# A change to a kernel

A Trainium2 kernel in Tile for eight cores. Each change is traced through the code before it is run; then its result is given, and at the end why.

## The inputs

From the reference program:

~~~python
kernel_name = 'mk_xattn_ffn_d1_seqx_r4_246e97'
~~~

The reference program's inputs, by name, type and shape, before any split over the cores:

~~~text
x: bfloat16 [2, 1024, 256]
ctx_1024: bfloat16 [2, 77, 256]
L0_xattn_Wq: bfloat16 [256, 256]
L0_xattn_bq: bfloat16 [256]
L0_xattn_Wk: bfloat16 [256, 256]
L0_xattn_bk: bfloat16 [256]
L0_ffn_Wr: bfloat16 [256, 8]
L0_ffn_W1: bfloat16 [8, 256, 1024]
L0_ffn_b1: bfloat16 [8, 1024]
L0_ffn_W2: bfloat16 [8, 1024, 256]
L0_ffn_b2: bfloat16 [8, 256]
~~~

## The kernel

This version passes the check below.

~~~python
from concourse import mybir
import concourse.bass as bass
from concourse.libnrt import PhysicalAddress, logical_to_physical_core_id
from concourse.replica_groups import get_dma_mask_from_physical
BF = mybir.dt.bfloat16
F32 = mybir.dt.float32
I16 = mybir.dt.int16
I32 = mybir.dt.int32
U32 = mybir.dt.uint32
PE_, ACT_, DVE_ = mybir.EngineType.PE, mybir.EngineType.Activation, mybir.EngineType.DVE
ALU = mybir.AluOpType
ACTF = mybir.ActivationFunctionType
AX = mybir.AxisListType
NC8 = ("core_a", "core_b", "hbm")
L = 77
C = 56
E = 8
def input_shard_spec():
    return {"x": (None, NC8, None)}
def kernel(tc, ins, outs):
    nc = tc.nc
    x, ctx = ins["x"], ins["ctx_1024"]
    Wq, bq, Wk, bk = (ins["L0_xattn_" + n] for n in ("Wq", "bq", "Wk", "bk"))
    Wr, W1, b1, W2, b2 = (ins["L0_ffn_" + n] for n in ("Wr", "W1", "b1", "W2", "b2"))
    out = outs[0]
    V, S, G, T = nc.vector, nc.scalar, nc.gpsimd, nc.tensor
    groups = [list(range(8))]
    with (
        tc.sbuf_pool(name="sb", bufs=1) as sb,
        tc.psum_pool(name="psy", bufs=1) as psy,
        tc.psum_pool(name="ps", bufs=6) as ps,
    ):
        cnt = [0]
        def sbt(shape, dt, name):
            return sb.tile(shape, dt, name=name)
        def pst(shape, dt=F32):
            cnt[0] += 1
            return ps.tile(shape, dt, tag="ps", name=f"ps{cnt[0]}")
        def scopy(o, i):
            S.activation(o, i, ACTF.Copy)
        ms = tc.manual_schedule()
        ms.__enter__()
        xt = sbt([128, 2, 256], BF, "xt")
        ct = sbt([L, 2, 256], BF, "ct")
        wq = sbt([128, 2, 256], BF, "wq")
        wk = sbt([128, 2, 256], BF, "wk")
        wr = sbt([128, 2, 8], BF, "wr")
        rqk = sbt([4, 128], BF, "rqk")
        rb1 = sbt([64, 128], BF, "rb1")
        b2r = sbt([8, 256], BF, "b2r")
        w1 = sbt([128, E, 2, 1024], BF, "w1")
        w2 = sbt([128, E, 8, 256], BF, "w2")
        nc.sync.dma_start(out=xt[:], in_=x.rearrange("b t d -> t b d"))
        nc.scalar.dma_start(out=wk[:], in_=Wk.rearrange("(k p) d -> p k d", p=128))
        nc.sync.dma_start(out=wq[:], in_=Wq.rearrange("(k p) d -> p k d", p=128))
        nc.scalar.dma_start(out=ct[:], in_=ctx.rearrange("b t d -> t b d"))
        nc.sync.dma_start(out=rqk[0:2, :], in_=bq.rearrange("(k p) -> k p", p=128))
        nc.scalar.dma_start(out=rqk[2:4, :], in_=bk.rearrange("(k p) -> k p", p=128))
        for e in range(E):
            nc.sync.dma_start(out=w1[:, e], in_=W1[e].rearrange("(k p) f -> p k f", p=128))
            nc.sync.dma_start(out=w2[:, e], in_=W2[e].rearrange("(k p) d -> p k d", p=128))
            if e == 1:
                nc.sync.dma_start(out=b2r[:], in_=b2[:, :])
        pid = nc.sync.partition_id()
        ident = sbt([128, 128], BF, "ident")
        ones = sbt([128, 128], BF, "ones")
        zeros = sbt([128, 128], BF, "zeros")
        pw = sbt([128, 2], F32, "pw")
        mean_w = sbt([128, 128], BF, "mean_w")
        eights = sbt([128, 128], BF, "eights")
        w8f = sbt([128, 8], F32, "w8f")
        w8r = sbt([1, 8], BF, "w8r")
        upper8 = sbt([128, 128], BF, "upper8")
        slot = sbt([128, E, C], I16, "slot")
        wrc = sbt([128, 2, 8], F32, "wrc")
        wrh = sbt([128, 2, 2, 9], BF, "wrh")
        V.memset(ones[:], 1.0)
        V.memset(zeros[:], 0.0)
        V.memset(pw[:], -0.5)
        V.memset(mean_w[:], 1.0 / 256)
        V.memset(eights[:], 8.0)
        V.memset(wrh[:, 0, :, 8:9], -1.0 / 256)
        V.memset(wrh[:, 1, :, 8:9], 0.0)
        G.affine_select(out=ident[:], in_=ones[:], compare_op=ALU.is_equal, fill=0.0,
                        base=0, pattern=[[-1, 128]], channel_multiplier=1)
        nc.gpsimd.dma_start(out=wr[:], in_=Wr.rearrange("(k p) e -> p k e", p=128))
        nc.gpsimd.dma_start(out=rb1[:], in_=b1.rearrange("e (k p) -> (e k) p", p=128))
        G.iota(w8f[:], pattern=[[-1, 8]], base=8, channel_multiplier=0,
               allow_small_or_imprecise_dtypes=True)
        G.tensor_copy(w8r[:], w8f[0:1, :])
        G.affine_select(out=upper8[:], in_=eights[:], compare_op=ALU.is_gt, fill=0.0,
                        base=0, pattern=[[1, 128]], channel_multiplier=-1)
        def warm(n):
            pw_ = pst([128, 64])
            for _ in range(n):
                T.matmul(pw_[:], ones[:], ones[:, 0:64], start=True, stop=True)
        fall = [sbt([128, 8, 256], BF, f"fall{b}") for b in range(2)]
        st = sbt([128, 2, 6], F32, "st")
        mv = sbt([128, 2, 2], F32, "mv")
        ve = sbt([128, 2], F32, "ve")
        r1 = sbt([128, 2], F32, "r1")
        xn = sbt([128, 2, 256], BF, "xn")
        xT = sbt([128, 2, 2, 128], BF, "xT")
        A = sbt([128, 2, 256], BF, "A")
        ctxT = sbt([128, 2, 2, L], BF, "ctxT")
        bqk = sbt([128, 4], BF, "bqk")
        b1c = sbt([128, 64], BF, "b1c")
        uv = sbt([128, 4], F32, "uv")
        vb = sbt([128, 2, 128], BF, "vb")
        M = sbt([128, 2, 2, L], BF, "M")
        xnT = sbt([128, 2, 2, 128], BF, "xnT")
        warm(36)
        for b in range(2):
            V.bn_stats(st[:, b], xt[:, b])
        for b in range(2):
            V.bn_aggr(mv[:, b], st[:, b])
        V.tensor_scalar(ve[:], mv[:, :, 1], 1e-5, None, ALU.add)
        G.tensor_tensor(r1[:], ve[:], pw[:], ALU.pow)
        px = pst([128, 2, 2, 128], BF)
        for b in range(2):
            for k in range(2):
                T.transpose(px[:, b, k, :], xt[:, b, k * 128:(k + 1) * 128], ident[:])
        scopy(xT[:], px[:])
        warm(10)
        pas = [None, None]
        for m in (1, 0):
            pas[m] = pst([128, 256])
            for k in range(2):
                T.matmul(pas[m][:], wk[:, k, m * 128:(m + 1) * 128], wq[:, k, :], start=(k == 0), stop=(k == 1))
        V.tensor_scalar(A[:, 1, :], pas[1][:], 1.0 / 32, None, ALU.mult)
        S.activation(A[:, 0, :], pas[0][:], ACTF.Copy, scale=1.0 / 32)
        pr = pst([128, 4], BF)
        T.transpose(pr[:], rqk[:], ident[:4, :4])
        pc = pst([128, 2, 2, L + 1], BF)
        for k in range(2):
            for b in range(2):
                T.transpose(pc[:, k, b, 0:L], ct[:, b, k * 128:(k + 1) * 128], ident[:L, :L])
        scopy(ctxT[:], pc[:, :, :, 0:L])
        pwr = pst([128, 8])
        for k in range(2):
            T.matmul(pwr[:], mean_w[:], wr[:, k, :], start=(k == 0), stop=(k == 1))
        V.tensor_copy(bqk[:], pr[:])
        puv = pst([128, 4])
        for m in range(2):
            for k in range(2):
                T.matmul(puv[:, m:m + 1], wk[:, k, m * 128:(m + 1) * 128], bqk[:, k:k + 1], start=(k == 0), stop=(k == 1))
        for m in range(2):
            for k in range(2):
                T.matmul(puv[:, 2 + m:3 + m], wq[:, k, m * 128:(m + 1) * 128], bqk[:, 2 + k:3 + k], start=(k == 0), stop=(k == 1))
        G.tensor_scalar(xn[:, 1], xt[:, 1], mv[:, 1, 0:1], r1[:, 1:2], ALU.subtract, ALU.mult)
        V.tensor_scalar(xn[:, 0], xt[:, 0], mv[:, 0, 0:1], r1[:, 0:1], ALU.subtract, ALU.mult)
        V.tensor_scalar(uv[:], puv[:], 1.0 / 32, None, ALU.mult)
        V.tensor_tensor(wrc[:], wr[:], pwr[:].unsqueeze(1).to_broadcast([128, 2, 8]), ALU.subtract)
        V.tensor_copy(wrh[:, 0, :, 0:8], wrc[:])
        V.tensor_tensor(wrh[:, 1, :, 0:8], wrc[:], wrh[:, 0, :, 0:8], ALU.subtract)
        G.tensor_copy(vb[:], uv[:, 0:2].unsqueeze(2).to_broadcast([128, 2, 128]))
        warm(4)
        pxn = pst([128, 2, 2, 128], BF)
        for k in range(2):
            T.transpose(pxn[:, 0, k, :], xn[:, 0, k * 128:(k + 1) * 128], ident[:])
        pm = pst([128, 2, 2, L])
        for m in range(2):
            for k in range(2):
                T.matmul(pm[:, m, :, :], A[:, k, m * 128:(m + 1) * 128], ctxT[:, k, :, :], start=(k == 0), stop=(k == 1))
        for k in range(2):
            T.transpose(pxn[:, 1, k, :], xn[:, 1, k * 128:(k + 1) * 128], ident[:])
        S.activation(M[:, 0], pm[:, 0], ACTF.Identity, bias=uv[:, 2:3])
        S.activation(M[:, 1], pm[:, 1], ACTF.Identity, bias=uv[:, 3:4])
        V.tensor_copy(xnT[:], pxn[:])
        G.iota(slot[:], pattern=[[-1, E], [8, C]], base=8, channel_multiplier=0)
        g = sbt([L, 2, 2, 9], BF, "g")
        pg = pst([L, 2, 9])
        for b in range(2):
            for i in range(4):
                k, h_ = i // 2, i % 2
                T.matmul(pg[:, b, :], ctxT[:, k, b, :], wrh[:, h_, k, :], start=(i == 0), stop=(i == 3))
        warm(6)
        psc = pst([128, 2, L])
        for b in range(2):
            for k in range(2):
                T.matmul(psc[:, b], xnT[:, b, k, :], M[:, k, b, :], start=(k == 0), stop=False)
            for k in range(2):
                T.matmul(psc[:, b], vb[:, k, :], ctxT[:, k, b, :], start=False, stop=(k == 1))
        nmx = sbt([128, 2], F32, "nmx")
        Pe = sbt([128, 2, L], F32, "Pe")
        P = sbt([128, 2, L], BF, "P")
        sm = sbt([128, 2], F32, "sm")
        rs = sbt([128, 2], F32, "rs")
        PT = sbt([L, 2, 128], BF, "PT")
        V.tensor_copy(g[:, 0], pg[:])
        V.tensor_reduce(nmx[:], psc[:], AX.X, ALU.max, negate=True)
        V.tensor_tensor(g[:, 1], pg[:], g[:, 0], ALU.subtract)
        for b in range(2):
            S.activation(Pe[:, b], psc[:, b], ACTF.Exp, bias=nmx[:, b:b + 1], accum_out=sm[:, b:b + 1])
        pys = [psy.tile([128, 256], F32, name=f"py{b}") for b in range(2)]
        for b in range(2):
            T.matmul(pys[b][:], ident[:], xt[:, b], start=True, stop=False, skip_group_check=True)
        plg = pst([128, 2, 9])
        T.matmul(plg[:], zeros[:], ones[:, 0:18], start=True, stop=False, skip_group_check=True)
        for b in range(2):
            for i in range(4):
                k, h_ = i // 2, i % 2
                T.matmul(plg[:, b], xT[:, b, k, :], wrh[:, h_, k, :], start=False, stop=False, skip_group_check=True)
        warm(18)
        V.reciprocal(rs[:], sm[:])
        V.tensor_tensor(P[:], Pe[:], rs[:].unsqueeze(2).to_broadcast([128, 2, L]), ALU.mult)
        ppt = pst([L, 2, 128], BF)
        for b in range(2):
            T.transpose(ppt[:, b], P[:, b], ident[:])
        V.tensor_copy(PT[:], ppt[:])
        warm(6)
        for b in range(2):
            for h_ in range(2):
                T.matmul(plg[:, b], PT[:, b], g[:, h_, b, :], start=False, stop=(h_ == 1), skip_group_check=True)
        for b in range(2):
            T.matmul(pys[b][:], PT[:, b], ct[:, b, :], start=False, stop=False, skip_group_check=True)
        warm(20)
        lm = sbt([128, 2], F32, "lm")
        ew = sbt([128, 2, 8], F32, "ew")
        code = sbt([128, 2], F32, "code")
        oh = sbt([128, 2, 8], BF, "oh")
        ohr = sbt([128, 2, 8], F32, "ohr")
        pos = sbt([128, 2], F32, "pos")
        nmu = sbt([128, 2], F32, "nmu")
        mu = sbt([128, 2], F32, "mu")
        nmr = sbt([128, 1], F32, "nmr")
        lg = sbt([128, 2, 8], F32, "lg")
        sq = sbt([128, 256], F32, "sq")
        ssq = sbt([128, 2], F32, "ssq")
        ve2 = sbt([128, 2], F32, "ve2")
        r2 = sbt([128, 2], F32, "r2")
        h = sbt([128, 2, 256], BF, "h")
        nb2 = sbt([128, 2], F32, "nb2")
        el = sbt([128, 2, 8], F32, "el")
        pe = sbt([128, 2], F32, "pe")
        pmx = sbt([128, 2], F32, "pmx")
        ohg = sbt([128, 2, 8], BF, "ohg")
        Sm = sbt([128, 2, E, C], BF, "Sm")
        Sg = sbt([128, 2, E, C], BF, "Sg")
        V.tensor_copy(nmu[:], plg[:, :, 8])
        V.tensor_reduce(lm[:], plg[:, :, 0:8], AX.X, ALU.max)
        for b in range(2):
            S.activation(sq[:], pys[b][:], ACTF.Square, bias=nmu[:, b:b + 1], accum_out=ssq[:, b:b + 1])
        for b in range(2):
            V.scalar_tensor_tensor(ew[:, b], plg[:, b, 0:8], lm[:, b:b + 1], w8f[:], ALU.is_equal, ALU.mult)
        V.tensor_reduce(code[:], ew[:], AX.X, ALU.max)
        V.tensor_tensor(oh[:], w8f[:].unsqueeze(1).to_broadcast([128, 2, 8]),
                        code[:].unsqueeze(2).to_broadcast([128, 2, 8]), ALU.is_equal)
        V.tensor_scalar(mu[:], nmu[:], -1.0, None, ALU.mult)
        V.tensor_copy(lg[:], plg[:, :, 0:8])
        V.tensor_scalar(ve2[:], ssq[:], 1.0 / 256, 1e-5, ALU.mult, ALU.add)
        G.tensor_tensor(r2[:], ve2[:], pw[:], ALU.pow)
        prk = pst([128, 2, 8])
        T.matmul(prk[:], zeros[:], ones[:, 0:16], start=True, stop=False, skip_group_check=True)
        for b in range(2):
            T.matmul(prk[:, b], ones[0:1, :], w8r[:], start=False, stop=False, skip_group_check=True)
        T.matmul(prk[:, 1], eights[:], oh[:, 0], start=False, stop=False, skip_group_check=True)
        for b in range(2):
            T.matmul(prk[:, b], upper8[:], oh[:, b], start=False, stop=True, skip_group_check=True)
        warm(16)
        prb = pst([128, 64], BF)
        T.transpose(prb[:], rb1[:], ident[:64, :64])
        pcnt = pst([128, 8])
        for b in range(2):
            T.matmul(pcnt[:], ones[:], oh[:, b], start=(b == 0), stop=(b == 1))
        warm(24)
        for b in range(2):
            V.tensor_tensor_reduce(ohr[:, b], oh[:, b], prk[:, b], 1.0, 0.0, ALU.mult, ALU.add, pos[:, b:b + 1])
        for b in range(2):
            V.tensor_scalar(Sm[:, b], slot[:], pos[:, b:b + 1], None, ALU.is_equal)
        V.tensor_tensor(nmr[:], nmu[:, 1:2], r2[:, 1:2], ALU.mult)
        S.activation(h[:, 1], pys[1][:], ACTF.Identity, bias=nmr[:], scale=r2[:, 1:2])
        V.tensor_scalar(h[:, 0], pys[0][:], mu[:, 0:1], r2[:, 0:1], ALU.subtract, ALU.mult)
        V.scalar_tensor_tensor(nb2[:], lm[:], -1.0, r2[:], ALU.mult, ALU.mult)
        for b in range(2):
            S.activation(el[:, b], lg[:, b], ACTF.Exp, bias=nb2[:, b:b + 1], scale=r2[:, b:b + 1],
                         accum_out=pe[:, b:b + 1])
        V.tensor_copy(b1c[:], prb[:])
        hs = sbt([128, 2, E, C], BF, "hs")
        pds = {}
        for hf in range(2):
            for k in range(2):
                pd = pst([128, 4, C])
                pds[hf, k] = pd
                for b in range(2):
                    T.matmul(pd[:], h[:, b, k * 128:(k + 1) * 128], Sm[:, b, hf * 4:hf * 4 + 4, :],
                             start=(b == 0), stop=(b == 1))
        for k in range(2):
            V.tensor_copy(hs[:, k, 0:4, :], pds[0, k][:])
        STs = sbt([C, E, 2, 128], BF, "STs")
        ohT = sbt([8, 2, 128], BF, "ohT")
        def build_st(j):
            pt_ = pst([C, 2, 2, 128], BF)
            for i in range(2):
                for b in range(2):
                    T.transpose(pt_[:, i, b, :], Sg[:, b, 2 * j + i, :], ident[:])
            V.tensor_copy(STs[:, 2 * j:2 * j + 2], pt_[:])
        def b2_prep():
            po_ = pst([8, 2, 128], BF)
            for b in range(2):
                T.transpose(po_[:, b, :], ohg[:, b], ident[:])
            V.tensor_copy(ohT[:], po_[:])
        def b2_term():
            for b in range(2):
                T.matmul(pys[b][:], ohT[:, b, :], b2r[:], start=False, stop=False, skip_group_check=True)
        gls = {}
        osb = {}
        def mm1(e):
            gl = sb.tile([128, 8, C], BF, tag="gl", bufs=3, name=f"gl{e}")
            gls[e] = gl
            for hf in range(2):
                p1 = pst([128, 4, C])
                for j in range(4):
                    ft = hf * 4 + j
                    for k in range(2):
                        T.matmul(p1[:, j], w1[:, e, k, ft * 128:(ft + 1) * 128], hs[:, k, e, :],
                                 start=(k == 0), stop=(k == 1))
                z = sb.tile([128, 4, C], BF, tag="z", bufs=4, name=f"z{e}{hf}")
                V.tensor_tensor(z[:], p1[:], b1c[:, e * 8 + hf * 4:e * 8 + hf * 4 + 4].unsqueeze(2).to_broadcast([128, 4, C]), ALU.add)
                S.activation(gl[:, hf * 4:hf * 4 + 4], z[:], ACTF.Gelu)
        def mm2(e):
            p2 = pst([C, 256])
            for ft in range(8):
                T.matmul(p2[:], gls[e][:, ft], w2[:, e, ft, :], start=(ft == 0), stop=(ft == 7))
            o = sb.tile([C, 256], BF, tag="o", bufs=4, name=f"o{e}")
            osb[e] = o
            scopy(o[:], p2[:])
        def comb(e):
            for b in range(2):
                T.matmul(pys[b][:], STs[:, e, b, :], osb[e][:], start=False, stop=(e == E - 1),
                         skip_group_check=True)
        key = sbt([128, 8], F32, "key")
        m8 = sbt([128, 8], F32, "m8")
        i8 = sbt([128, 8], U32, "i8")
        ef = sbt([128, 2], F32, "ef")
        kB = sbt([128, 1], F32, "kB")
        sel = sbt([128, 1], F32, "sel")
        dif = sbt([128, 1], F32, "dif")
        ovd = sbt([128, 2], F32, "ovd")
        ovi = sbt([128, 2], I32, "ovi")
        ovn = sbt([128, 2], I32, "ovn")
        mm1(0)
        V.scalar_tensor_tensor(key[:], pcnt[:], 8.0, w8f[:], ALU.mult, ALU.add)
        V.reciprocal(pmx[:], pe[:])
        for k in range(2):
            V.tensor_copy(hs[:, k, 4:8, :], pds[1, k][:])
        mm1(1)
        for b in range(2):
            V.tensor_scalar(ohg[:, b], oh[:, b], pmx[:, b:b + 1], None, ALU.mult)
            V.tensor_scalar(Sg[:, b], slot[:], pos[:, b:b + 1], pmx[:, b:b + 1], ALU.is_equal, ALU.mult)
        V.max(m8[:], key[:])
        V.max_index(i8[:], m8[:], key[:])
        V.tensor_copy(ef[:], i8[:, 0:2])
        V.tensor_scalar(kB[:], m8[:, 0:1], float(8 * C), None, ALU.subtract)
        V.tensor_tensor(sel[:], kB[:], m8[:, 1:2], ALU.is_gt)
        V.tensor_scalar(ovd[:], ef[:], float(8 * C), None, ALU.subtract)
        V.scalar_tensor_tensor(dif[:], ovd[:, 0:1], float(8 * C), ovd[:, 1:2], ALU.subtract, ALU.subtract)
        V.scalar_tensor_tensor(ovd[:, 1:2], dif[:], sel[:, 0:1], ovd[:, 1:2], ALU.mult, ALU.add)
        V.tensor_tensor(dif[:], ef[:, 0:1], ef[:, 1:2], ALU.subtract)
        V.tensor_copy(ovi[:, 0:1], i8[:, 0:1])
        V.scalar_tensor_tensor(ovi[:, 1:2], dif[:], sel[:, 0:1], ef[:, 1:2], ALU.mult, ALU.add)
        V.tensor_copy(ovn[:, 0:1], m8[:, 0:1])
        V.tensor_tensor(ovn[:, 1:2], kB[:], m8[:, 1:2], ALU.max)
        mm2(0)
        mm1(2)
        mm2(1)
        build_st(0)
        mm1(3)
        b2_prep()
        mm2(2)
        comb(0)
        for e in range(3, E):
            if e + 1 < E:
                mm1(e + 1)
            if e < 6:
                build_st(e - 2)
            if e == 5:
                b2_term()
            mm2(e)
            comb(e - 2)
        comb(E - 2)
        comb(E - 1)
        def overflow(w):
            e = nc.values_load(ovi[0:1, w:w + 1], engines=[PE_, DVE_], min_val=0, max_val=E - 1,
                               skip_runtime_bounds_check_because="an index from max_index over 8 experts")
            pw_ = sb.tile([128, 2], F32, name=f"ov_pos{w}")
            V.tensor_scalar(pw_[:], pos[:], ovd[:, w:w + 1], None, ALU.add)
            s2 = sb.tile([128, 2, C], BF, name=f"ov_s{w}")
            g2 = sb.tile([128, 2, C], BF, name=f"ov_g{w}")
            for b in range(2):
                V.tensor_scalar(s2[:, b], slot[:, 0], pw_[:, b:b + 1], None, ALU.is_equal)
                V.tensor_scalar(g2[:, b], slot[:, 0], pw_[:, b:b + 1], pmx[:, b:b + 1], ALU.is_equal, ALU.mult)
            b1e = sb.tile([128, 8], BF, name=f"ov_b{w}")
            V.tensor_copy(b1e[:], b1c[:].rearrange("p (e f) -> p e f", e=E)[:, bass.ds(e, 1), :].rearrange("p o f -> p (o f)"))
            pd = pst([128, 2, C])
            for k in range(2):
                for b in range(2):
                    T.matmul(pd[:, k], h[:, b, k * 128:(k + 1) * 128], s2[:, b], start=(b == 0), stop=(b == 1))
            hs2 = sb.tile([128, 2, C], BF, name=f"ov_h{w}")
            V.tensor_copy(hs2[:], pd[:])
            pt_ = pst([C, 2, 128], BF)
            for b in range(2):
                T.transpose(pt_[:, b, :], g2[:, b], ident[:])
            st2 = sb.tile([C, 2, 128], BF, name=f"ov_st{w}")
            V.tensor_copy(st2[:], pt_[:])
            gl2 = sb.tile([128, 8, C], BF, name=f"ov_gl{w}")
            z2 = sb.tile([128, 8, C], BF, name=f"ov_z{w}")
            for hf in range(2):
                p1 = pst([128, 4, C])
                for j in range(4):
                    ft = hf * 4 + j
                    for k in range(2):
                        T.matmul(p1[:, j], w1[:, bass.ds(e, 1), k, ft * 128:(ft + 1) * 128].rearrange("p o f -> p (o f)"),
                                 hs2[:, k], start=(k == 0), stop=(k == 1))
                V.tensor_tensor(z2[:, hf * 4:hf * 4 + 4], p1[:],
                                b1e[:, hf * 4:hf * 4 + 4].unsqueeze(2).to_broadcast([128, 4, C]), ALU.add)
                S.activation(gl2[:, hf * 4:hf * 4 + 4], z2[:, hf * 4:hf * 4 + 4], ACTF.Gelu)
            p2 = pst([C, 256])
            for ft in range(8):
                T.matmul(p2[:], gl2[:, ft], w2[:, bass.ds(e, 1), ft, :].rearrange("p o f -> p (o f)"),
                         start=(ft == 0), stop=(ft == 7))
            o2 = sb.tile([C, 256], BF, name=f"ov_o{w}")
            V.tensor_copy(o2[:], p2[:])
            for b in range(2):
                T.matmul(pys[b][:], st2[:, b, :], o2[:], start=False, stop=True, skip_group_check=True)
        why = "a token count"
        n0 = nc.values_load(ovn[0:1, 0:1], engines=[PE_, ACT_, DVE_], min_val=0, max_val=4095,
                            skip_runtime_bounds_check_because=why)
        with tc.If(n0 > 8 * C + 8):
            overflow(0)
            n1 = nc.values_load(ovn[0:1, 1:2], engines=[PE_, ACT_, DVE_], min_val=0, max_val=4095,
                                skip_runtime_bounds_check_because=why)
            with tc.If(n1 > 8 * C + 8):
                overflow(1)
        fins = [sbt([128, 256], BF, f"fin{b}") for b in range(2)]
        V.tensor_copy(fins[0][:], pys[0][:])
        scopy(fins[1][:], pys[1][:])
        ms.__exit__(None, None, None)
        pieces = [(b, slice(q * 64, q * 64 + 64)) for b in range(2) for q in range(2)]
        with tc.collective(replica_groups=groups, shared_outs=[f[:] for f in fall], sems=4) as cc:
            for arm in tc.SwitchCoreId([mybir.EngineType.Pool], n=128):
                rank = arm.logical % 8
                phys = [logical_to_physical_core_id(arm.logical - rank + r, arm.node_id_4) for r in range(8)]
                root = PhysicalAddress.from_phys(phys[0], node_id=arm.pa.node_id)
                for i, (b, q) in enumerate(pieces):
                    cc.remote_dma(
                        fall[b][q, rank], fins[b][q, :], remote_sem=cc.sems[i], pid=root.pnc, routing_id=root.rid,
                        dma_engine_mask=get_dma_mask_from_physical(arm.pa.phys, root.phys))
                if rank == 0:
                    total = sum(get_dma_mask_from_physical(p, root.phys).bit_count() for p in phys)
                    for i, (b, q) in enumerate(pieces):
                        cc.wait_inc(cc.sems[i], total, acquire=[fall[b][q]])
        with tc.If(pid == 0):
            for b, q in pieces:
                nc.sync.dma_start(out=out[b].rearrange("(r t) d -> t r d", t=128)[q], in_=fall[b][q])
~~~

## The check

Each version is built for the chip and then run in the instruction-level simulator with its race detector on. The run must end, and the outputs must be finite and agree with the reference within bounds. A version can fail by a data race, a semaphore race, a deadlock, NaN or inf, wrong values, a read of memory that it has not written, or a refusal by the build. The simulator fills memory that was never written with NaN and refuses most reads of bytes that still belong to an earlier tile. Tile gives a tile its slot at its first write; tiles of one tag take their slots in the order in which the code first writes them, while other ready work may be reordered; a deadlock over slots is found when the kernel is built. The race detector takes semaphore waits and drains, with what follows from them, as order. Queue order serves between TensorE's matmuls and transposes, except in the row-tile case below; on another engine it does not order a compute instruction's write after an earlier compute instruction's read, whatever the distance. It also counts as data races, when nothing orders them, two engines on one PSUM bank and 32-partition quadrant, reads included; two matmuls from different row tiles of one tiling mode into one bank and quadrant; and two Pool instructions in which different Q7 cores both read or both write the same 16 partitions, the cores being counted from each operand's start partition. A wait on an engine's compute instruction covers its earlier compute instructions. Most reads of SBUF or PSUM bytes last written under another tensor's name are refused, padding included.

## Change 1, to the kernel above

~~~diff
--- before.py
+++ after.py
@@ -276,6 +276,34 @@
             S.activation(el[:, b], lg[:, b], ACTF.Exp, bias=nb2[:, b:b + 1], scale=r2[:, b:b + 1],
                          accum_out=pe[:, b:b + 1])
         V.tensor_copy(b1c[:], prb[:])
+        key = sbt([128, 8], F32, "key")
+        m8 = sbt([128, 8], F32, "m8")
+        i8 = sbt([128, 8], U32, "i8")
+        ef = sbt([128, 2], F32, "ef")
+        kB = sbt([128, 1], F32, "kB")
+        sel = sbt([128, 1], F32, "sel")
+        dif = sbt([128, 1], F32, "dif")
+        d2 = sbt([128, 1], F32, "d2")
+        mB = sbt([128, 1], F32, "mB")
+        ovd = sbt([128, 2], F32, "ovd")
+        ovi = sbt([128, 2], I32, "ovi")
+        ovn = sbt([128, 2], I32, "ovn")
+        V.scalar_tensor_tensor(key[:], pcnt[:], 8.0, w8f[:], ALU.mult, ALU.add)
+        V.max(m8[:], key[:])
+        V.max_index(i8[:], m8[:], key[:])
+        G.tensor_copy(ef[:], i8[:, 0:2])
+        V.tensor_scalar(kB[:], m8[:, 0:1], float(8 * C), None, ALU.subtract)
+        V.tensor_tensor(sel[:], kB[:], m8[:, 1:2], ALU.is_gt)
+        V.tensor_tensor(mB[:], kB[:], m8[:, 1:2], ALU.max)
+        G.tensor_scalar(ovd[:], ef[:], float(8 * C), None, ALU.subtract)
+        G.tensor_tensor(dif[:], ef[:, 0:1], ef[:, 1:2], ALU.subtract)
+        G.tensor_scalar(d2[:], dif[:], float(8 * C), sel[:, 0:1], ALU.subtract, ALU.mult)
+        G.tensor_scalar(dif[:], dif[:], sel[:, 0:1], None, ALU.mult)
+        G.tensor_tensor(ovd[:, 1:2], ovd[:, 1:2], d2[:], ALU.add)
+        G.tensor_tensor(ef[:, 1:2], ef[:, 1:2], dif[:], ALU.add)
+        G.tensor_copy(ovi[:], ef[:])
+        G.tensor_copy(ovn[:, 0:1], m8[:, 0:1])
+        G.tensor_copy(ovn[:, 1:2], mB[:])
         hs = sbt([128, 2, E, C], BF, "hs")
         pds = {}
         for hf in range(2):
@@ -329,18 +357,7 @@
             for b in range(2):
                 T.matmul(pys[b][:], STs[:, e, b, :], osb[e][:], start=False, stop=(e == E - 1),
                          skip_group_check=True)
-        key = sbt([128, 8], F32, "key")
-        m8 = sbt([128, 8], F32, "m8")
-        i8 = sbt([128, 8], U32, "i8")
-        ef = sbt([128, 2], F32, "ef")
-        kB = sbt([128, 1], F32, "kB")
-        sel = sbt([128, 1], F32, "sel")
-        dif = sbt([128, 1], F32, "dif")
-        ovd = sbt([128, 2], F32, "ovd")
-        ovi = sbt([128, 2], I32, "ovi")
-        ovn = sbt([128, 2], I32, "ovn")
         mm1(0)
-        V.scalar_tensor_tensor(key[:], pcnt[:], 8.0, w8f[:], ALU.mult, ALU.add)
         V.reciprocal(pmx[:], pe[:])
         for k in range(2):
             V.tensor_copy(hs[:, k, 4:8, :], pds[1, k][:])
@@ -348,19 +365,6 @@
         for b in range(2):
             V.tensor_scalar(ohg[:, b], oh[:, b], pmx[:, b:b + 1], None, ALU.mult)
             V.tensor_scalar(Sg[:, b], slot[:], pos[:, b:b + 1], pmx[:, b:b + 1], ALU.is_equal, ALU.mult)
-        V.max(m8[:], key[:])
-        V.max_index(i8[:], m8[:], key[:])
-        V.tensor_copy(ef[:], i8[:, 0:2])
-        V.tensor_scalar(kB[:], m8[:, 0:1], float(8 * C), None, ALU.subtract)
-        V.tensor_tensor(sel[:], kB[:], m8[:, 1:2], ALU.is_gt)
-        V.tensor_scalar(ovd[:], ef[:], float(8 * C), None, ALU.subtract)
-        V.scalar_tensor_tensor(dif[:], ovd[:, 0:1], float(8 * C), ovd[:, 1:2], ALU.subtract, ALU.subtract)
-        V.scalar_tensor_tensor(ovd[:, 1:2], dif[:], sel[:, 0:1], ovd[:, 1:2], ALU.mult, ALU.add)
-        V.tensor_tensor(dif[:], ef[:, 0:1], ef[:, 1:2], ALU.subtract)
-        V.tensor_copy(ovi[:, 0:1], i8[:, 0:1])
-        V.scalar_tensor_tensor(ovi[:, 1:2], dif[:], sel[:, 0:1], ef[:, 1:2], ALU.mult, ALU.add)
-        V.tensor_copy(ovn[:, 0:1], m8[:, 0:1])
-        V.tensor_tensor(ovn[:, 1:2], kB[:], m8[:, 1:2], ALU.max)
         mm2(0)
         mm1(2)
         mm2(1)
@@ -376,10 +380,14 @@
                 build_st(e - 2)
             if e == 5:
                 b2_term()
-            mm2(e)
+            if e + 1 < E:
+                mm2(e)
             comb(e - 2)
-        comb(E - 2)
-        comb(E - 1)
+        p2 = pst([C, 256])
+        for ft in range(8):
+            T.matmul(p2[:], gls[E - 1][:, ft], w2[:, E - 1, ft, :], start=(ft == 0), stop=(ft == 7))
+            if ft == 3:
+                comb(E - 2)
         def overflow(w):
             e = nc.values_load(ovi[0:1, w:w + 1], engines=[PE_, DVE_], min_val=0, max_val=E - 1,
                                skip_runtime_bounds_check_because="an index from max_index over 8 experts")
@@ -432,6 +440,9 @@
                                 skip_runtime_bounds_check_because=why)
             with tc.If(n1 > 8 * C + 8):
                 overflow(1)
+        osb[E - 1] = sbt([C, 256], BF, "o_last")
+        scopy(osb[E - 1][:], p2[:])
+        comb(E - 1)
         fins = [sbt([128, 256], BF, f"fin{b}") for b in range(2)]
         V.tensor_copy(fins[0][:], pys[0][:])
         scopy(fins[1][:], pys[1][:])
~~~

### Trace

1. The hunks in order.
   - Hunk 1 moves the overflow tiles (`key` to `ovn`) and their arithmetic to just after `V.tensor_copy(b1c[:], prb[:])`. It adds `d2` and `mB` ([128, 1] F32) and puts most of the small arithmetic on Pool.
   - Hunks 2 and 3 delete the old declarations and the old VectorE chain.
   - Hunk 4 skips `mm2(7)` in the loop and writes it out as `p2` (tag `ps`, 6 buffers), with `comb(6)` after its fourth matmul.
   - Hunk 5 puts the copy of `p2` into a new tile `o_last` ([56, 256] BF), and `comb(7)`, after the `tc.If`.

2. Do the moved reads have their writers first? `key` reads `pcnt` and `w8f`. `pcnt` is written by `T.matmul(pcnt[:], ones[:], oh[:, b], ...)` for b = 0, 1, which stands above the new place, and `w8f` by `G.iota` near the top. `m8`, `i8`, `kB`, `sel` and `mB` are each written before they are read. On Pool, `ef` comes from `i8[:, 0:2]`, whose eight columns `V.max_index` fills. `d2` is written whole before `ovd[:, 1:2]` uses it. Every byte has a writer under its own name.

3. Are the values the same? Take e0 and e1 as the two indices, with 8*C = 448.
   - The old code had `dif` = (e0 - 448 - 448) - (e1 - 448) = e0 - e1 - 448, and `ovd1` = sel*dif + e1 - 448.
   - The new code has `ovd` = ef - 448, `dif` = e0 - e1, `d2` = (e0 - e1 - 448)*sel, and `ovd1` = e1 - 448 + d2. These are equal: with sel = 1 both give e0 - 896, with sel = 0 both give e1 - 448.
   - The index was `ovi1` = sel*(e0 - e1) + e1. Now `dif` is multiplied by sel in place and added to `ef[:, 1:2]`, and `ovi` copies both columns.
   - `ovd` reads `ef` before `ef[:, 1:2]` changes, and `d2` reads the unscaled `dif`.
   - `ovn` gets `m8[:, 0]` and max(kB, m8[:, 1]) as before. All of these are small integers in fp32, so the conversions to I32 are exact.

4. Are the Pool operands legal? Each Pool operand is an SBUF tile; `pcnt`, the only PSUM operand of the chain, is read by VectorE. The Trainium skill's PSUM page bars Pool from PSUM, and that bar is kept. Pool takes an immediate 448.0 with the [128, 1] pointer `sel[:, 0:1]`, both fp32; the kernel already gives Pool a `tensor_scalar` with two pointers in `xn`. Nothing printed refuses the mix of an immediate and a pointer, though it is a form not otherwise used here.

5. Can the Pool chain race? The eight cores are not ordered by program order between themselves. The skill's GPSIMD page says that stale bytes arise when an instruction reads partitions that another core wrote. Every new Pool operand starts at partition 0 and covers 128, so core k stays on 16k to 16k+15 throughout. Rewriting `dif` after `d2` reads it, and `ef[:, 1:2]` after `ovd` and `dif` read it, is a write after a read on one engine. Tile records such pairs from its access history and emits the waits; `manual_schedule` fixes the order and does not remove them. The old VectorE chain had the same shape, with `dif` read and then rewritten at once. The hand-over from VectorE to Pool, and from `ovi` and `ovn` to `values_load`, is tracked in the same way.

6. Can the engines wait in a circle here? VectorE needs `pcnt` from earlier TensorE work. Pool needs VectorE results that precede it. VectorE, ScalarE and TensorE want the Pool results only at `values_load` and, for `ovd`, inside `overflow`, far later. The line is acyclic. `pcnt` is also freed earlier than before.

7. Loop tail by hand.
   - At e = 3: `mm1(4)`, `build_st(1)`, `mm2(3)`, `comb(1)`.
   - At e = 5: `mm1(6)`, `build_st(3)`, `b2_term`, `mm2(5)`, `comb(3)`.
   - At e = 6: `mm1(7)`, `mm2(6)`, `comb(4)`.
   - At e = 7: no `mm1`, no `mm2`, then `comb(5)`.
   - After it, `p2` takes ft 0 to 3, `comb(6)` runs, then ft 4 to 7.

   `osb[6]` exists from `mm2(6)` and `gls[7]` from `mm1(7)`. With `comb(0)` earlier and `comb(7)` at the end, each expert is combined once.

8. Does `comb(6)` disturb the open group of `p2`? Its targets are `pys[0]` and `pys[1]`, in pool `psy`, which are other banks than the `ps` slots. The `first_mm` of `p2` clears only its own bank, and `comb` has `start=False`. The group is undisturbed.

9. Can `p2` held over the If exhaust the slots? It keeps one of 6 until `scopy(osb[E - 1][:], p2[:])`. `overflow(0)` first-writes `pd`, `pt_`, `p1`, `p1`, `p2`: five tiles, and five slots are left. `overflow(1)` needs five more, and each earlier one has been read inside `overflow(0)`.
   If slots went strictly round, `overflow(1)`'s `pd` would land on the held slot and hang. Slots come from a free pool, however, and the code before the change shows it. There `pcnt`, four `pds` and two `p1` make seven tiles, and `pcnt` was read only after both `p1` adds on VectorE. A strict rotation would have hung there. With the free pool, `pds[0, k]` had been freed. No cycle forms.

10. Is the outer `p2` overwritten by name? `overflow` assigns its own local `p2`, as does `mm2`, so the outer name still means expert 7's tile.

11. Is `pys` right with `overflow` before `comb(7)`? The overflow matmuls use `start=False, stop=True`, and then `comb(7)` uses `start=False`. The skill's PSUM page gives `last_mm` no effect on the bits, so `comb(7)` still adds. Whether the branch is taken or not, the sum is the same up to fp32 order. `fins` follow `comb(7)` and read completed sums through tracked dependencies. Space grows by 512 bytes and two small tiles, beside weights of 64 KiB per partition.

12. Weighing: no fault was found. The riskiest new access is the read of `p2` after the If, with its slot held through both branches; the free-pool assignment and the five remaining slots close it. The mixed scalars on Pool leave a small doubt. The forecast is a pass.

Verdict before the run: it passes the check (chance of passing: 86 in 100).

### Result

The version deadlocked.

~~~text
concourse.bass_interp.DeadlockException: Deadlock detected!
Tile ps59_907 (needed by I-892, BassTileConditionalBlock from kernel.py::437) is waiting for a slot of tag 'ps' of pool 'ps' (bufs=6); only 1 of that tag's slots is held (by ps58_876), but this control-flow block can't start until as many are free as its body uses.
If the tiles on a line above must be live at the same time, raise bufs= for their tag or give some of them another tag.
Core 0, ins I-1026, InstActivation from kernel.py::40 deadlocked waiting for instruction I-892, BassTileConditionalBlock from kernel.py::437 to start in instruction I-1026
Core 0, ins I-1027, InstMatmult from kernel.py::358 deadlocked waiting for instruction I-1026, InstActivation from kernel.py::40 to complete in instruction I-1027
Core 0, ins I-1027, InstMatmult from kernel.py::358 deadlocked waiting for instruction I-954, InstMatmult from kernel.py::433 to start in instruction I-1027
Core 0, ins I-1027, InstMatmult from kernel.py::358 deadlocked waiting for instruction I-892, BassTileConditionalBlock from kernel.py::437 to start in instruction I-1027
Core 0, ins I-1027, InstMatmult from kernel.py::358 deadlocked waiting for instruction I-1023, InstMatmult from kernel.py::433 to start in instruction I-1027
Core 0, ins I-1028, InstMatmult from kernel.py::358 deadlocked waiting for instruction I-1026, InstActivation from kernel.py::40 to complete in instruction I-1028
Core 0, ins I-1028, InstMatmult from kernel.py::358 deadlocked waiting for instruction I-1027, InstMatmult from kernel.py::358 to start in instruction I-1028
Core 0, ins I-1031, InstTensorCopy from kernel.py::447 deadlocked waiting for instruction I-10
~~~

## Trying a fix

The message's first line says that I-892, the block of line 437, cannot start: `ps59_907` wants a slot of tag 'ps' (bufs=6), and `ps58_876` holds one. Counting the `pst` calls, number 58 is the outer `p2` and number 59 is `pd` of `overflow(0)`. With the nested `overflow(1)` the body of `tc.If(n0 > 8 * C + 8)` makes ten such tiles, likely reckoned as all six slots, and five are free. The only reader that frees `p2` by copying it out, I-1026 (`scopy`), stands after the block and waits for it. That closes the circle, and hunk 5 set it off. Step 9 counted five tiles per call instead of the whole block. A repair can release `p2` before the block. The two `psy` banks and six `ps` banks fill PSUM, so another tag or more buffers has no room.

~~~diff
--- before.py
+++ after.py
@@ -389,4 +389,6 @@
             if ft == 3:
                 comb(E - 2)
+        osb[E - 1] = sbt([C, 256], BF, "o_last")
+        scopy(osb[E - 1][:], p2[:])
         def overflow(w):
             e = nc.values_load(ovi[0:1, w:w + 1], engines=[PE_, DVE_], min_val=0, max_val=E - 1,
@@ -441,6 +443,4 @@
             with tc.If(n1 > 8 * C + 8):
                 overflow(1)
-        osb[E - 1] = sbt([C, 256], BF, "o_last")
-        scopy(osb[E - 1][:], p2[:])
         comb(E - 1)
         fins = [sbt([128, 256], BF, f"fin{b}") for b in range(2)]
~~~

The copy now precedes the block, so all six `ps` slots can be free when it starts, as in the kernel before the change. Only `o_last`, 512 bytes of SBUF in its own slot, lives across the block, and `comb(7)` still adds after it. The space total is unchanged. What remains is a second fault hidden by the deadlock, such as the Pool chain's mix of immediate and pointer scalars; its order and values were recounted, so a pass is likely. Chance of passing: 89 in 100.

The patched version passed the check.

The run confirms that copying `p2` out before the block cures the fault, though the patched version was not run on a chip. Taken with the failed run it also bears out "likely reckoned as all six slots": the block could not start with five free, and with at most six free it starts. "Only `o_last`" is false: `comb(E - 1)` also reads `STs` and adds to `pys`, which live across the block too. The patch gives up the copy's place behind the branch and keeps `comb(7)` there.

## Why change 1 failed

The deciding rule comes from the message: a control-flow block starts only once its tag has as many free slots as its body uses. The nested block belongs to that body. The message does not print the need, but five free slots were too few and the tag has six, so it is six. Before the change, the `scopy` inside `mm2(7)` stood ahead of the `tc.If`, so no `ps` slot had to stay held across it.

On a chip. The build stops while the instructions are being ordered, so no program exists and nothing reaches a chip.

The trace in hindsight. Step 9 asked the right question, then counted slots tile by tile: "five slots are left" and "each earlier one has been read inside `overflow(0)`". It let tiles of the nested call take slots that came free while the block was already running. A `tc.If` is scheduled as a discrete unit, so its whole body has to be counted against what is free at entry.

The rotation argument in step 9 does not bear on block entry, and it miscounts: `warm(24)` also takes a `ps` tile, so eight tiles, not seven, run from `pcnt` to the second `p1`. Step 6 looked for a circle only around the moved arithmetic. Step 12 repeats the error of step 9 with "the five remaining slots". The Pool chain of steps 3 to 5 and the reordered tail of steps 7 and 8 stand unchanged in the patched version, which passed.

To carry over. When a pool tile is held across a `tc.If`, as when its last reader is moved to after the block, count the tag's free slots at the block's entry against what the whole body, nested blocks included, needs. Here ten tiles needed six slots, so the need is not simply the number of tiles, but a slot that is only released after the block is not among the free ones.
